# A change to a kernel

A Trainium2 kernel in raw Bass for eight cores. Each change is traced through the code before it is run; then its result is given, and at the end why.

## The inputs

From the reference program:

~~~python
kernel_name = 'mk_sandwich_d1_jaxref_1024_b5df21'
~~~

The reference program's inputs, by name, type and shape, before any split over the cores:

~~~text
L0_attn_x: float32 [4, 4096, 1024]
L0_attn_w_qkv: float32 [3072, 1024]
L0_attn_b_qkv: float32 [3072]
L0_attn_w_out: float32 [1024, 1024]
L0_attn_b_out: float32 [1024]
L0_attn_omega: float32 [2, 16, 64, 32]
L0_attn_quad_nodes: float32 [2]
L0_attn_quad_weights: float32 [2]
L0_ffn_rail_maker: float32 [4, 64, 16, 16]
L0_ffn_rail_up_proj: float32 [4, 64, 64, 16]
L0_ffn_w_cproj: float32 [1024, 16384]
~~~

## The kernel

This version passes the check below. Parts that the changes do not touch are left out, as marked.

~~~python
import numpy as np
from collections import Counter
from contextlib import ExitStack
import concourse.bass as bass
import concourse.mybir as mybir
from concourse.bass_utils import run_bass_kernel_spmd
F32 = mybir.dt.float32
BF16 = mybir.dt.bfloat16
AF = mybir.ActivationFunctionType
ALU = mybir.AluOpType
AP = bass.AP
B, T, DM = 4, 4096, 1024
NOWN = 2048
DB = 8
# ... lines 15 to 20 left out
NB, NC = 16, 8
NT = 16
NG = 16
STR = [(g, tb) for tb in range(4) for g in range(2)] + [(g, tb) for g in range(2, NG) for tb in range(4)]
# ... lines 25 to 38 stand in the diff
HEADS = ((0, 6), (6, 12), (12, 16))
def p_order(b):
# ... lines 41 to 50 left out
    own, inner, z_in = NC <= b < NB, a >= NC, z >= NC
# ... lines 52 to 102 left out
    own, inner = NC <= b < NB, a >= NC
# ... lines 104 to 120 left out
P_USE = [u for b in range(-1, NB + 1) for u in p_order(b)]
# ... lines 122 to 127 stand in the diff
    return 4 * b + j + 1
def nk_count(b, h):
    return 2 * b + h + 1 if b < NC else NC + b + 1
def build_nc():
# ... lines 132 to 139 left out
    bvo_row = dram_in("bvo_row", (1, 2 * DM))
# ... lines 141 to 157 left out
    with es:
        def sb(n, shp, dt):
            return es.enter_context(nc.sbuf_tensor(n, list(shp), dt))
# ... lines 161 to 164 left out
        sel2_bf = sb("sel2_bf", (128, 2), BF16)
# ... lines 166 to 173 stand in the diff
        cscale_sb = sb("cscale_sb", (128, 1), F32)
# ... lines 175 to 182 left out
        st2 = sb("st2", (128, 12), F32)
# ... lines 184 to 200 left out
        S = {s: es.enter_context(nc.semaphore("sem_" + s)) for s in SEMS}
        with nc.psum_tensor("psS", [128, 512], F32) as psS, \
             nc.psum_tensor("psX", [128, 1024], F32) as psX, \
             nc.psum_tensor("psF0", [128, 512], F32) as psF0, \
             nc.psum_tensor("psF1", [128, 512], F32) as psF1, \
             nc.psum_tensor("psP0", [128, 512], F32) as psP0, \
             nc.psum_tensor("psP1", [128, 512], F32) as psP1, \
             nc.psum_tensor("psP2", [128, 512], F32) as psP2:
            psF, psP = [psF0, psF1], [psP0, psP1, psP2]
        with nc.psum_tensor("ps_below", [128, 5 * 512], F32), \
             nc.psum_tensor("psPt0", [128, 1024], BF16) as psPt0, \
             nc.psum_tensor("psPt1", [128, 1024], BF16) as psPt1, \
             nc.psum_tensor("psPt2", [128, 1024], BF16) as psPt2:
            psPt = [psPt0, psPt1, psPt2]
# ... lines 215 to 217 left out
        def sba(n, shp, dt):
            return es_attn.enter_context(nc.sbuf_tensor(n, list(shp), dt))
        wk_bf = sba("wk_bf", (128, DB * 1024), BF16)
        wv_bf = sba("wv_bf", (128, DB * 1024), BF16)
        wq_bf = sba("wq_bf", (128, DB * 1024), BF16)
# ... lines 223 to 228 stand in the diff
        va = [sba("va0", (128, 2 * 1056), BF16), sba("va1", (128, 2 * 1056), BF16)]
        kT = [sba("kT0", (128, 2048), BF16), sba("kT1", (128, 2048), BF16)]
        pk = sba("pk", (128, 1024), F32)
        eK = sba("eK", (128, 1024), BF16)
        sK = sba("sK", (128, 1024), BF16)
# ... lines 234 to 244 left out
        kf = sbo("kf", (128, 2048), BF16)
        ctx = [sbo("ctx0", (128, DM), BF16), sbo("ctx1", (128, DM), BF16)]
        ctxT = [sbo("ctxT0", (128, DM), BF16), sbo("ctxT1", (128, DM), BF16)]
        Am = sbo("Am", (128, 2 * 1024), BF16)
        ao = [sbo("ao0", (128, 512), F32), sbo("ao1", (128, 512), F32)]
# ... lines 250 to 258 stand in the diff
        l3 = [sb("l3_%d" % i, (128, 4 * 1024), BF16) for i in range(2)]
# ... lines 260 to 264 left out
        def tensor_program(t):
            n = Counter()
            heldP, heldF = {}, {}
            def p_bank(use, freed, count):
                assert P_USE[n["P"]] == use
                n["P"] += 1
                k = P_BANK[use]
                if k in heldP:
                    t.wait_ge(S[heldP[k][0]], heldP[k][1])
                heldP[k] = (freed, count)
                return k
            def f_bank(use, freed, count):
# ... lines 277 to 281 left out
                heldF[k] = (freed, count)
                return psF[k]
            def turn(bank, src):
                for db in range(DB):
                    m = t.transpose(psPt[bank][:, db * 128:(db + 1) * 128],
# ... lines 287 to 302 stand in the diff
                bank = p_bank(("TL", 0, k), "a_tl", k + 1)
                t.wait_ge(S["v_lt"], k + 1)
                turn(bank, lnt[k % 2]).then_inc(S["p_tl"], 1)
            def proj(k, w, b, i, jj):
                for db in range(DB):
                    c = db * 1024 + (2 * i + jj) * 128
                    m = t.matmul(psP[k][:, jj * 256:(jj + 1) * 256], w[:, c:c + 128],
                                 AP(xT[b % 2], db * 128, [[2048, 128], [1024, 2], [1, 128]]),
                                 start=(db == 0), stop=(db == DB - 1))
                return m
            def proj_k(b, i, jj):
# ... lines 314 to 323 stand in the diff
                        t.wait_ge(S["dwk1"], 16)
                m = proj(P_BANK["K", b, i], wk_bf, b, i, jj)
                if jj:
                    m.then_inc(S["p_k"], 1)
            def proj_q(b, i, jj):
                if jj == 0:
                    p_bank(("Q", b, i), "a_zq", 4 * (b - NC) + i + 1)
                    if b == NC and i == 0:
                        t.wait_ge(S["dwq"], 16)
                m = proj(P_BANK["Q", b, i], wq_bf, b, i, jj)
                if jj:
                    m.then_inc(S["p_q"], 1)
# ... lines 336 to 355 stand in the diff
                for hf in halves:
                    for tt in range(2):
                        for q in range(4):
                            sc, c = (4 * hf + q) * 256 + tt * 128, 16 * hf + 8 * tt + 2 * q
                            m = t.matmul(ps[:, c:c + 2], sq[:, sc:sc + 128], sel2_bf[:, :],
                                         start=True, stop=True)
                m.then_inc(S["p_nk"], 1)
            def om_k(b, u):
                h, tt = u // 2, u % 2
                ps = f_bank(("MK", b, u), "v_znk", 4 * b + u + 1)
# ... lines 366 to 372 left out
            def norm_q(b):
                ps = f_bank(("NQ", b, 0), "v_nq", b - NC + 1)
                t.wait_ge(S["a_sqq"], 2 * (b - NC) + 2)
# ... lines 376 to 387 left out
            def spread_q(a, i):
                ps = f_bank(("BQ", a, i), "v_znq", 4 * (a - NC) + i + 1)
                t.wait_ge(S["a_rnq"], a - NC + 1)
                spread(ps, rnQ, i).then_inc(S["p_bq"], 1)
# ... lines 392 to 398 left out
            def om_q(a, i):
                ps = f_bank(("MQ", a, i), "a_fq", 4 * (a - NC) + i + 1)
                t.wait_ge(S["v_znq"], 4 * (a - NC) + i + 1)
# ... lines 402 to 408 stand in the diff
                    for hh in range(2):
                        kw = {} if hh == 0 else {"tile_position": (0, 64)}
                        kc = c * 1024 + p * 128 + hh * 64
                        vc = c * 1056 + (2 * p + hh) * 66
# ... lines 413 to 416 left out
                m.then_inc(S["p_S"], 1)
            def key_sums(a, c, chunks):
                n["ks"] += 1
                ps = f_bank(("KS", a, c), "v_ks", n["ks"])
# ... lines 421 to 426 left out
                m.then_inc(S["p_ks"], 1)
            def scores(a, c, h):
                k = 4 * (a - NC) + 2 * c + h
# ... lines 430 to 436 stand in the diff
                    for hh in range(2):
                        kw = {} if hh == 0 else {"tile_position": (64, 0)}
                        m = t.matmul(psX[:, hh * 512 + pp * 128:hh * 512 + pp * 128 + 128],
                                     kf[hh * 64:hh * 64 + 64, k0:k0 + 128],
                                     qf[hh * 64:hh * 64 + 64, s0:s0 + 128],
                                     start=True, stop=True, **kw)
                m.then_inc(S["p_x"], 1)
            def context(a, c, g):
                u = 6 * (a - NC) + 3 * c + g
                ps = psP[p_bank(("C", a, 3 * c + g), "v_ctx", u + 1)]
                t.wait_ge(S["v_A"], 4 * (a - NC) + 2 * c + (1 if g == 0 else 2))
                t.wait_ge(S["a_S"], 1 + 2 * (a - NC) + c)
                t.wait_ge(S["v_ks"], NC + 2 * (a - NC) + c)
                h0, h1 = HEADS[g]
                for p in range(h0 // 2, h1 // 2):
# ... lines 452 to 454 left out
                    for e in range(2):
                        ca = (p // 4) * 1024 + e * 512 + (p % 4) * 128
                        vc = c * 1056 + (2 * p + e) * 66
                        m = t.matmul(ps[:, o + 65 * e:o + 65 * e + 65], Am[:, ca:ca + 128],
                                     va[a % 2][:, vc:vc + 65], start=False, stop=(e == 1))
                m.then_inc(S["p_c"], 1)
# ... lines 461 to 478 stand in the diff
                else:
                    t.wait_ge(S["drt"], 32)
# ... lines 481 to 490 left out
            t.wait_ge(S["deye"], 16)
# ... lines 492 to 497 left out
            t.wait_ge(S["dcst"], 16 * 2)
# ... lines 499 to 571 left out
            for b in range(NC, NB):
                a, z = b - 1, b - 2
                inner, z_in = a >= NC, z >= NC
# ... lines 575 to 725 left out
            def late_tl(k):
                t.wait_ge(S["a_ge"], n["ra"])
                t.wait_ge(S["v_lt"], k + 1)
                turn(0, lnt[k % 2]).then_inc(S["p_tl"], 1)
                n["tl"] = k + 1
            def c_proj(T):
# ... lines 732 to 737 left out
                for cc in range(8):
                    if tt == 0 and cc % 4 == 0:
                        t.wait_ge(S["a_ge"], 2 * st + cc // 4 + 1)
                    for oh in range(2):
                        c = (T % 2) * 1024 + oh * 512
                        m = t.matmul(psB[:, c:c + 512],
                                     hb[st % 3][:, cc * 512 + tt * 128:cc * 512 + tt * 128 + 128],
# ... lines 745 to 754 stand in the diff
            n["tl"] = NA
# ... lines 756 to 763 left out
        def vector_program(v):
            def stats(dst, src, slot):
                v.bn_stats(st6[:, 12 * slot:12 * slot + 6], src[:, 0:512])
                v.bn_stats(st6[:, 12 * slot + 6:12 * slot + 12], src[:, 512:1024])
                v.drain()
                return v.bn_aggr(dst, st6[:, 12 * slot:12 * slot + 12])
            def ln1_stats(b, tt):
                v.wait_ge(S["dxl%d" % tt], 16 * (b + 1))
                stats(mv1[:, 2 * tt:2 * tt + 2], xl[tt], tt).then_inc(S["v_st1"], 1)
            def ln1_apply(b, tt):
                v.wait_ge(S["a_rs1"], b + 1)
                if b:
                    v.wait_ge(S["p_tx"], 2 * (b - 1) + tt + 1)
                v.tensor_scalar(lnx[tt][:, :], xl[tt][:, :], mv1[:, 2 * tt:2 * tt + 1],
                                rs1[:, 2 + tt:3 + tt], op0=ALU.subtract,
                                op1=ALU.mult).then_inc(S["v_lnx"], 1)
            def tx(b, tt):
                v.wait_ge(S["p_tx"], 2 * b + tt + 1)
                if b >= 2:
# ... lines 783 to 799 stand in the diff
                v.tensor_scalar(nrmK[:, c], psF[F_BANK["NK", b, h]][:, c],
                                1e-24, NSCALE, op0=ALU.max, op1=ALU.mult).then_inc(S["v_nk"], 1)
            def norm_q(b):
                v.wait_ge(S["p_nq"], b - NC + 1)
                v.tensor_scalar(nrmQ[:, :], psF[F_BANK["NQ", b, 0]][:, 0:256], 1e-24, NSCALE,
                                op0=ALU.max, op1=ALU.mult).then_inc(S["v_nq"], 1)
# ... lines 806 to 816 left out
            def zn_q(a, i):
                u = 4 * (a - NC) + i
                v.wait_ge(S["p_bq"], u + 1)
# ... lines 820 to 823 left out
            def feat_k(b, h):
                v.wait_ge(S["a_fk"], 2 * b + h + 1)
                if h == 0 and b >= 2:
                    v.wait_ge(S["p_S"], 2 * (b - 1))
                    v.wait_ge(S["p_ks"], b - 1 if b - 2 < NC else NC + 2 * (b - 1 - NC))
                v.tensor_scalar(eK[:, :], eK[:, :], E20, EM20, op0=ALU.min, op1=ALU.max)
                v.drain()
                v.tensor_tensor(AP(kT[b % 2], h * 512, [[2048, 128], [1024, 2], [1, 512]]),
                                AP(sK, 0, [[1024, 128], [512, 2], [1, 512]]),
                                AP(eK, 0, [[1024, 128], [512, 2], [1, 512]]),
                                op=ALU.mult).then_inc(S["v_fk"], 1)
            def feat_q(a, i):
                v.wait_ge(S["a_fq"], 4 * (a - NC) + i + 1)
                if a > NC and i == 0:
                    v.wait_ge(S["p_c"], 6 * (a - NC))
                e = eQ[:, (i % 2) * 512:(i % 2) * 512 + 512]
                s = sQ[:, (i % 2) * 512:(i % 2) * 512 + 512]
                v.tensor_scalar(e, e, E20, EM20, op0=ALU.min, op1=ALU.max)
                v.drain()
                v.tensor_tensor(qf[:, i * 512:i * 512 + 512], s, e,
                                op=ALU.mult).then_inc(S["v_fq"], 1)
# ... lines 845 to 851 left out
            def mask(a, c, h):
                k = 4 * (a - NC) + 2 * c + h
                v.wait_ge(S["p_x"], k + 1)
                if k >= 2:
                    v.wait_ge(S["p_c"], 6 * (a - NC) + 3 * (c - 1) + (2 if h == 0 else 3))
                v.tensor_tensor(AP(Am, h * 1024, [[2048, 128], [128, 8], [1, 128]]),
                                AP(psX, 0, [[1024, 128], [128, 8], [1, 128]]),
                                AP(tri_bf, 0, [[128, 128], [0, 8], [1, 128]]),
                                op=ALU.mult).then_inc(S["v_A"], 1)
            def context(a, c, g):
# ... lines 862 to 864 left out
                ps = psP[P_BANK["C", a, 3 * c + g]]
                v.wait_ge(S["p_c"], u + 1)
                if a > NC and g == 0:
                    v.wait_ge(S["p_tc"], 2 * (a - 1 - NC) + c + 1)
                v.tensor_scalar(dnm[:, 0:nh], AP(ps, 64, [[512, 128], [65, nh]]), 1e-6, None, op0=ALU.max)
                v.drain()
                v.reciprocal(dnm[:, 6:6 + nh], dnm[:, 0:nh])
                v.drain()
                v.tensor_tensor(AP(ctx[c], h0 * 64, [[DM, 128], [64, nh], [1, 64]]),
# ... lines 874 to 886 stand in the diff
            def out_resid(k):
                r = k % 2
                v.wait_ge(S["a_r2"], k + 1)
                v.wait_ge(S["dai%d" % r], 16 * (k // 2 + 1))
                v.wait_ge(S["dxt%d" % r], 16 * (k // 2 + 1))
                v.scalar_tensor_tensor(xt[r][:, :], ai[r][:, :], rs2[:, NT + k:NT + k + 1], xt[r][:, :],
                                       op0=ALU.mult, op1=ALU.add).then_inc(S["v_x1"], 1)
                v.tensor_tensor(cm2[:, k:k + 1], mv2[:, 2 * k:2 * k + 1], rs2[:, NT + k:NT + k + 1],
                                op=ALU.mult)
            def out_stats(k):
                v.drain()
                stats(mv3[:, 2 * (k % 2):2 * (k % 2) + 2], xt[k % 2], k % 2).then_inc(S["v_s3"], 1)
            def out_norm(k):
                tt = k % 2
                v.wait_ge(S["a_r3"], k + 1)
                if k >= 2:
                    v.wait_ge(S["p_tl"], k - 1)
                v.tensor_scalar(lnt[tt][:, :], xt[k % 2][:, :], mv3[:, 2 * tt:2 * tt + 1],
                                rs3[:, 2 + tt:3 + tt], op0=ALU.subtract,
                                op1=ALU.mult).then_inc(S["v_lt"], 1)
# ... lines 907 to 911 left out
                                op=ALU.mult).then_inc(S["v_rb"], 1)
# ... lines 913 to 919 stand in the diff
            ln1_stats(0, 1)
            ln1_apply(0, 0)
            ln1_apply(0, 1)
            tx(0, 0)
# ... lines 924 to 926 left out
            v.wait_ge(S["din"], 16 * 3)
            v.tensor_scalar(small_f[:, 0:3], qnw_sb[:, 0:3], 0.0, None, op0=ALU.max)
            v.drain()
            v.tensor_scalar(small_f[:, 3:6], small_f[:, 0:3], 2.0, 1e-18, op0=ALU.mult,
                            op1=ALU.max)
# ... lines 932 to 941 stand in the diff
            v.tensor_scalar(svecs[:, 6:9], small_f[:, 0:3], INV_SQRT32, None, op0=ALU.mult)
            v.drain()
            v.tensor_scalar(svecs[:, 9:12], svecs[:, 6:9], cscale_sb[:, 0:1], None,
                            op0=ALU.mult).then_inc(S["v_cst"], 1)
# ... lines 946 to 963 left out
# ... lines 964 to 975 stand in the diff
# ... lines 976 to 978 left out
# ... lines 979 to 993 stand in the diff
                a, z = b - 1, b - 2
                inner, nxt, z_in = a >= NC, b + 1 < NB, z >= NC
# ... lines 996 to 1008 stand in the diff
                    feat_q(a, 0)
                    zn_q(a, 2)
# ... lines 1011 to 1035 stand in the diff
                    mask(a, 1, 0)
# ... lines 1037 to 1046 left out
                if inner:
# ... lines 1048 to 1055 stand in the diff
                if inner:
# ... lines 1057 to 1083 stand in the diff
            mask(a, 1, 0)
            context(a, 0, 1)
# ... lines 1086 to 1101 stand in the diff
                r = tile % 4
# ... lines 1103 to 1105 left out
                v.tensor_tensor(oacc[:, c + h0:c + h1], oacc[:, c + h0:c + h1], x1t[r][:, h0:h1],
                                op=ALU.add).then_inc(S["v_fin"], 1)
            def last_bias(tile):
                r = tile % 4
                v.wait_ge(S["a_rf"], tile + 1)
                v.scalar_tensor_tensor(rsf[:, 8 + r:9 + r], smf[:, 4 + r:5 + r], rsf[:, 4 + r:5 + r],
                                       cm2[:, tile:tile + 1], op0=ALU.mult,
                                       op1=ALU.subtract).then_inc(S["v_nmf"], 1)
# ... lines 1114 to 1154 left out
        def scalar_program(a_):
            a = a_
            def rstd(ready, count, var, tmp, out, done, eps=EPS):
                a.wait_ge(S[ready], count)
                a.activation(tmp, var, AF.Ln, bias=EPS)
                a.drain()
                a.activation(out, tmp, AF.Exp, scale=-0.5).then_inc(S[done], 1)
            def ln1_rstd(b):
                rstd("v_st1", 2 * b + 2, AP(mv1, 1, [[4, 128], [2, 2]]), rs1[:, 0:2], rs1[:, 2:4], "a_rs1")
            def evict(z, ps, i, col):
                for jj in range(2):
                    c = i * 512 + jj * 256
                    m = a.activation(z[:, c:c + 256], ps[:, jj * 256:jj * 256 + 256], AF.Identity,
                                     bias=bqkv_sb[:, col + 2 * i + jj:col + 1 + 2 * i + jj])
# ... lines 1169 to 1177 stand in the diff
                    a.wait_ge(S["p_mk"], 4 * (b - 1) + 2 * (i // 2) + 2)
                evict(zK, psP[P_BANK["K", b, i]], i, 8).then_inc(S["a_zk"], 1)
            def evict_q(b, i):
                a.wait_ge(S["p_q"], 4 * (b - NC) + i + 1)
                if b > NC:
                    a.wait_ge(S["v_znq"], 4 * (b - NC - 1) + i + 1)
                evict(zQ, psP[P_BANK["Q", b, i]], i, 0).then_inc(S["a_zq"], 1)
            def square_k(b, j):
                a.drain()
                if b > NC:
                    a.wait_ge(S["p_nq"], b - NC)
# ... lines 1189 to 1192 left out
            def square_q(b, j):
                a.drain()
# ... lines 1195 to 1204 left out
            def inv_q(b):
# ... lines 1206 to 1208 left out
                a.activation(rnQ[:, :], nrmQ[:, :], AF.Exp, scale=-0.5,
                             bias=cst_b[:, 2:3]).then_inc(S["a_rnq"], 1)
            def feat_k(b, h):
                a.wait_ge(S["v_znk"], 4 * b + 2 * h + 2)
                if b or h:
                    a.wait_ge(S["v_fk"], 2 * b + h)
                w = 9 if b < NC else 6
                for r in range(2):
                    e, q, x = (AP(y, 32 * r, [[1024, 128], [64, 16], [1, 32]]) for y in (eK, sK, pk))
                    a.activation(e, x, AF.Exp, bias=svecs[:, 4 + r:5 + r], scale=svecs[:, 1 + r:2 + r])
                    m = a.activation(q, x, AF.Square, scale=svecs[:, w + 1 + r:w + 2 + r])
                m.then_inc(S["a_fk"], 1)
            def feat_q(q, i):
                u = 4 * (q - NC) + i
                r = slice((i % 2) * 512, (i % 2) * 512 + 512)
                a.wait_ge(S["p_mq"], u + 1)
                if u >= 2:
                    a.wait_ge(S["v_fq"], u - 1)
                ps = psF[F_BANK["MQ", q, i]]
# ... lines 1228 to 1252 stand in the diff
            def rstd3(k):
                tt = k % 2
                rstd("v_s3", k + 1, mv3[:, 2 * tt + 1:2 * tt + 2], rs3[:, tt:tt + 1],
                     rs3[:, 2 + tt:3 + tt], "a_r3")
            def rstd3_two(k):
                a.wait_ge(S["v_s3"], k + 2)
                a.activation(rs3[:, 0:2], AP(mv3, 1, [[4, 128], [2, 2]]), AF.Ln, bias=EPS)
                a.drain()
                a.activation(rs3[:, 2:4], rs3[:, 0:2], AF.Exp, scale=-0.5).then_inc(S["a_r3"], 2)
            def tl(k):
                a.wait_ge(S["p_tl"], k + 1)
                if k < 4:
                    if k:
                        a.wait_ge(S["dl3"], 16 * k)
                    a.copy(stg[:, :], psPt[P_BANK["TL", 0, k]][:, :]).then_inc(S["a_tl"], 1)
                else:
                    bank = P_BANK["TL", 0, k] if k < NA else 0
                    if k == 4:
                        a.wait_ge(S["p_v"], 4 * NB)
                    a.copy(l3[k // 4][:, (k % 4) * 1024:(k % 4) * 1024 + 1024],
                           psPt[bank][:, :]).then_inc(S["a_tl"], 1)
# ... lines 1274 to 1280 left out
                             AF.Gelu).then_inc(S["a_ge"], 1)
# ... lines 1282 to 1289 stand in the diff
            square_k(0, 0)
            a.wait_ge(S["v_sv"], 1)
            a.activation(small_f[:, 9:12], small_f[:, 3:6], AF.Ln)
            a.drain()
            a.activation(svecs[:, 0:3], small_f[:, 9:12], AF.Exp, scale=0.5)
            a.activation(small_f[:, 3:6], small_f[:, 6:9], AF.Ln)
            a.drain()
            a.activation(small_f[:, 0:3], small_f[:, 3:6], AF.Exp,
                         scale=0.25).then_inc(S["a_sv"], 1)
# ... lines 1299 to 1302 left out
            a.wait_ge(S["v_cst"], 1)
# ... lines 1304 to 1309 left out
            feat_k(0, 1)
            evict_k(1, 3)
# ... lines 1312 to 1328 stand in the diff
                square_k(b, 0)
                ln1_rstd(b + 1)
                evict_k(b, 2)
# ... lines 1332 to 1374 stand in the diff
                    tl(k - 1)
                feat_k(b, 1)
# ... lines 1377 to 1382 left out
                square_q(b, 0)
# ... lines 1384 to 1389 stand in the diff
                square_q(b, 1)
# ... lines 1391 to 1418 stand in the diff
            def last_rstd(tile):
# ... lines 1420 to 1423 left out
                a.drain()
                a.activation(rsf[:, r:r + 1], smf[:, 8 + r:9 + r], AF.Ln, bias=EPS, scale=1.0 / DM)
                a.drain()
# ... lines 1427 to 1450 left out
        def sync_program(s):
            for tt in range(2):
                s.dma_start(xl[tt][:, :], tok(x_carry, tt)).then_inc(S["dxl%d" % tt], 16)
            for sbuf, dr in ((qnw_sb, qnw_col), (bqkv_sb, bqkv_c), (cscale_sb, cscale)):
                s.dma_start(sbuf[:, :], dr[:, :]).then_inc(S["din"], 16)
            def x_load(b, tt):
                if b:
                    s.wait_ge(S["v_lnx"], 2 * (b - 1) + tt + 1)
                src = tok(x_carry, 2 * b + tt) if b < NC else tok(x_own, 2 * (b - NC) + tt)
# ... lines 1460 to 1473 stand in the diff
                    spill(b - 2, 3)
# ... lines 1475 to 1483 left out
            s.wait_ge(S["p_v"], 4 * NB)
# ... lines 1485 to 1488 left out
            s.wait_ge(S["v_lt"], NT)
# ... lines 1490 to 1506 left out
        def gpsimd_program(g):
# ... lines 1508 to 1510 left out
            g.dma_start(eye_bf[:, :], c_eye[:, :]).then_inc(S["deye"], 16)
# ... lines 1512 to 1515 left out
            for sbuf, dr in ((sel2_bf, c_sel2), (omega_bf, omega_bd)):
                g.dma_start(sbuf[:, :], dr[:, :]).then_inc(S["dcst"], 16)
            for j in range(2):
                g.dma_start(AP(wv_bf, j * 512, [[DB * 1024, 128], [1024, 8], [1, 512]]),
                            AP(wqkvT, 2048 + j * 512, [[3072, 128], [128 * 3072, 8], [1, 512]])
                            ).then_inc(S["dwv%d" % j], 16)
# ... lines 1522 to 1528 stand in the diff
            g.dma_start(dst, src).then_inc(S["dwq"], 16)
            g.dma_start(AP(wout_bf, 0, [[DB * 1024, 128], [1024, 8], [1, 1024]]),
                        AP(woutT, 0, [[1024, 128], [128 * 1024, 8], [1, 1024]])
                        ).then_inc(S["dwo"], 16)
# ... lines 1533 to 1536 left out
            def tile_in(k):
                r = k % 2
                if k >= 2:
                    g.wait_ge(S["v_x1"], k - 1)
# ... lines 1541 to 1543 left out
                if k >= 2:
                    g.wait_ge(S["dx1%d" % r], 16 * (k // 2))
                    g.wait_ge(S["v_lt"], k - 1)
# ... lines 1547 to 1588 left out
def stage_inputs(L0_attn_x, L0_attn_w_qkv, L0_attn_b_qkv, L0_attn_w_out,
# ... lines 1590 to 1596 left out
    bvo_row = np.ascontiguousarray(np.concatenate(
# ... lines 1598 to 1664 left out
~~~

## The check

Each version is built for the chip and then run in the instruction-level simulator with its race detector on. The run must end, and the outputs must be finite and agree with the reference within bounds. A version can fail by a data race, a semaphore race, a deadlock, NaN or inf, wrong values, a read of memory that it has not written, or a refusal by the build. The simulator fills memory that was never written with NaN and refuses most reads of bytes that still belong to an earlier tile. The race detector takes semaphore waits and drains, with what follows from them, as order. Queue order serves between TensorE's matmuls and transposes, except in the row-tile case below; on another engine it does not order a compute instruction's write after an earlier compute instruction's read, whatever the distance. It also counts as data races, when nothing orders them, two engines on one PSUM bank and 32-partition quadrant, reads included; two matmuls from different row tiles of one tiling mode into one bank and quadrant; and two Pool instructions in which different Q7 cores both read or both write the same 16 partitions, the cores being counted from each operand's start partition. A wait on an engine's compute instruction covers its earlier compute instructions. Most reads of SBUF or PSUM bytes last written under another tensor's name are refused, padding included.

## Change 1, to the kernel above

~~~diff
--- before.py
+++ after.py
@@ -25,14 +25,14 @@
 NSTR = len(STR)
 NA = 6
 SEMS = (
-    "din", "deye", "dcst", "dcs2", "dwk0", "dwk1", "dwv0", "dwv1", "dwq", "dwo", "drt", "dbf", "dlo",
+    "din", "deye", "dcst", "dcs2", "dwk0", "dwk1", "dwv0", "dwv1", "dwq", "dwo", "drt", "dbf",
     "dxl0", "dxl1", "dao0", "dao1", "dai0", "dai1", "dxt0", "dxt1", "dx10", "dx11", "dl3",
     "dwc0", "dwc1", "dlt", "dxr0", "dxr1", "dxr2", "dxr3", "dout",
-    "v_sv", "a_sv", "v_ini", "a_hi", "v_lo", "v_cst", "v_st1", "a_rs1", "v_lnx", "p_tx", "v_tx", "a_tx",
+    "v_sv", "a_sv", "v_ini", "v_cst", "v_st1", "a_rs1", "v_lnx", "p_tx", "v_tx", "a_tx",
     "p_k", "a_zk", "a_sqk", "p_nk", "v_nk", "a_rnk", "p_mk", "v_znk", "a_fk", "v_fk",
-    "p_tk", "v_tk", "p_q", "a_zq", "a_sqq", "p_nq", "v_nq", "a_rnq", "p_bq", "v_znq", "p_mq",
-    "a_fq", "v_fq", "p_v", "a_v", "p_S", "a_S", "p_ks", "v_ks", "p_x", "v_A", "p_c", "v_ctx",
-    "p_tc", "v_tc", "p_o", "a_o", "v_sh", "v_s2", "a_r2", "v_x1", "v_s3", "a_r3", "v_lt",
+    "p_tk", "a_tk", "p_q", "a_zq", "a_sqq", "p_nq", "v_nq", "a_rnq", "p_bq", "v_znq", "p_mq",
+    "a_fq", "v_fq", "p_v", "v_v", "p_S", "a_S", "p_ks", "v_ks", "p_x", "v_A", "p_c", "v_ctx",
+    "p_tc", "a_tc", "p_o", "v_o", "v_s2", "a_r2", "v_x1", "v_s3", "a_r3", "v_lt",
     "p_tl", "a_tl", "p_rb", "v_rb", "p_ra", "a_ge", "p_cp", "v_oa", "v_sm", "a_rf", "v_nmf",
     "a_ap", "v_fin",
 )
@@ -122,6 +122,12 @@
 F_USE = [u for b in range(NB + 1) for u in f_order(b)]
 P_BANK = {u: i % 3 for i, u in enumerate(P_USE)}
 F_BANK = {u: i % 2 for i, u in enumerate(F_USE)}
+def tx_done(b, tt):
+    if b < 2:
+        return "v_tx", 2 * b + tt + 1
+    if b <= NC:
+        return ("v_tx", b + 3) if tt == 0 else ("a_tx", b - 1)
+    return "a_tx", NC - 1 + 2 * (b - NC - 1) + tt + 1
 def v_count(b, j):
     if b < 2:
         return 4 * (j // 2) + 2 * b + j % 2 + 1
@@ -166,8 +172,6 @@
         eye_bf = sb("eye_bf", (128, 128), BF16)
         tri_bf = sb("tri_bf", (128, 128), BF16)
         diagmask_bf = sb("diagmask_bf", (128, 128), BF16)
-        biasrows = sb("biasrows", (2, 2 * DM), BF16)
-        ones2 = sb("ones2", (2, 128), BF16)
         onec = sb("onec", (128, 1), BF16)
         bqkv_sb = sb("bqkv_sb", (128, 16), F32)
         svecs = sb("svecs", (128, 12), F32)
@@ -223,6 +227,7 @@
         wout_bf = sba("wout_bf", (128, DB * 1024), BF16)
         xl = [sba("xl0", (128, DM), F32), sba("xl1", (128, DM), F32)]
         lnx = [sba("lnx0", (128, DM), BF16), sba("lnx1", (128, DM), BF16)]
+        bvo = sba("bvo", (128, 2 * DM), F32)
         xT = [sba("xT0", (128, 2048), BF16), sba("xT1", (128, 2048), BF16)]
         zK = sba("zK", (128, 2048), BF16)
         sq = sba("sq", (128, 2048), BF16)
@@ -250,9 +255,6 @@
         stg = sbo("stg", (128, DM), BF16)
         es_own.close()
         with nc.sbuf_tensor("rut_bf", [16, 16384], BF16) as rut_bf:
-            pass
-        with nc.sbuf_tensor("bvo_f", [1, 2 * DM], F32) as bvo_f, \
-             nc.sbuf_tensor("bvo_lo", [1, 2 * DM], BF16) as bvo_lo:
             pass
         es_attn.close()
         wc0 = sb("wc0", (128, 8 * 1024), BF16)
@@ -287,16 +289,15 @@
                                     src[:, db * 128:(db + 1) * 128], eye_bf[:, :])
                 return m
             def tx(b, tt):
-                freed = ("v_tx", 2 * b + tt + 1) if b <= NC else ("a_tx", 2 * (b - NC - 1) + tt + 1)
-                k = p_bank(("TX", b, tt), *freed)
+                k = p_bank(("TX", b, tt), *tx_done(b, tt))
                 t.wait_ge(S["v_lnx"], 2 * b + tt + 1)
                 turn(k, lnx[tt]).then_inc(S["p_tx"], 1)
             def tk(a, c):
-                k = p_bank(("TK", a, c), "v_tk", 2 * (a - NC) + c + 1)
+                k = p_bank(("TK", a, c), "a_tk", 2 * (a - NC) + c + 1)
                 t.wait_ge(S["v_fk"], 2 * a + 2)
                 turn(k, kT[a % 2][:, c * 1024:c * 1024 + 1024]).then_inc(S["p_tk"], 1)
             def tc(a, c):
-                k = p_bank(("TC", a, c), "v_tc", 2 * (a - NC) + c + 1)
+                k = p_bank(("TC", a, c), "a_tc", 2 * (a - NC) + c + 1)
                 t.wait_ge(S["v_ctx"], 6 * (a - NC) + 3 * c + 3)
                 turn(k, ctx[c]).then_inc(S["p_tc"], 1)
             def tl(k):
@@ -314,10 +315,9 @@
                 if jj == 0:
                     p_bank(("K", b, i), "a_zk", 4 * b + i + 1)
                     if i == 0:
-                        if b <= NC:
-                            t.wait_ge(S["v_tx"], 2 * b + 2)
-                        else:
-                            t.wait_ge(S["a_tx"], 2 * (b - NC))
+                        for tt in range(2):
+                            done, count = tx_done(b, tt)
+                            t.wait_ge(S[done], count)
                     if b == 0 and i == 0:
                         t.wait_ge(S["dwk0"], 16)
                     if b == 0 and i == 2:
@@ -336,20 +336,16 @@
             def proj_v(b, j, part):
                 oh, tt = j // 2, j % 2
                 if part == 0:
-                    p_bank(("V", b, j), "a_v", v_count(b, j))
+                    p_bank(("V", b, j), "v_v", v_count(b, j))
                     if b == 0 and tt == 0:
                         t.wait_ge(S["dwv%d" % oh], 16)
-                    if b == 0 and j == 0:
-                        t.wait_ge(S["a_hi"], 1)
-                        t.wait_ge(S["dlo"], 16)
                 ps = psP[P_BANK["V", b, j]]
                 for db in range(4 * part, 4 * part + 4):
-                    t.matmul(ps[:, :], xT[b % 2][:, tt * 1024 + db * 128:tt * 1024 + db * 128 + 128],
-                             wv_bf[:, db * 1024 + oh * 512:db * 1024 + oh * 512 + 512],
-                             start=(db == 0), stop=False)
+                    m = t.matmul(ps[:, :], xT[b % 2][:, tt * 1024 + db * 128:tt * 1024 + db * 128 + 128],
+                                 wv_bf[:, db * 1024 + oh * 512:db * 1024 + oh * 512 + 512],
+                                 start=(db == 0), stop=(db == 7))
                 if part:
-                    t.matmul(ps[:, :], ones2[:, :], biasrows[:, oh * 512:oh * 512 + 512],
-                             start=False, stop=True).then_inc(S["p_v"], 1)
+                    m.then_inc(S["p_v"], 1)
             def norm_k(b, h, halves):
                 ps = f_bank(("NK", b, h), "v_nk", nk_count(b, h))
                 t.wait_ge(S["a_sqk"], 2 * b + halves[-1] + 1)
@@ -402,7 +398,7 @@
                 om(ps, znQ, i).then_inc(S["p_mq"], 1)
             def state(a, c):
                 t.wait_ge(S["v_fk"], 2 * a + 2)
-                t.wait_ge(S["a_v"], v_count(a, 3))
+                t.wait_ge(S["v_v"], v_count(a, 3))
                 if a >= NC:
                     t.wait_ge(S["a_S"], 1 + 2 * (a - NC) + c)
                 for p in range(8):
@@ -430,7 +426,7 @@
                 if k:
                     t.wait_ge(S["v_A"], k)
                 t.wait_ge(S["v_fq"], 4 * (a - NC) + 2 * h + 2)
-                t.wait_ge(S["v_tk"], 2 * (a - NC) + c + 1)
+                t.wait_ge(S["a_tk"], 2 * (a - NC) + c + 1)
                 for pp in range(4):
                     s0 = (4 * h + pp) * 256 + c * 128
                     k0 = c * 1024 + (4 * h + pp) * 128
@@ -461,18 +457,17 @@
             def outp(a, j, part):
                 tt, oh = j // 2, j % 2
                 if part == 0:
-                    p_bank(("O", a, j), "a_o", 4 * (a - NC) + j + 1)
-                    t.wait_ge(S["v_tc"], 2 * (a - NC) + tt + 1)
+                    p_bank(("O", a, j), "v_o", 4 * (a - NC) + j + 1)
+                    t.wait_ge(S["a_tc"], 2 * (a - NC) + tt + 1)
                     if a == NC and j == 0:
                         t.wait_ge(S["dwo"], 16)
                 ps = psP[P_BANK["O", a, j]]
                 for db in range(4 * part, 4 * part + 4):
-                    t.matmul(ps[:, :], ctxT[tt][:, db * 128:db * 128 + 128],
-                             wout_bf[:, db * 1024 + oh * 512:db * 1024 + oh * 512 + 512],
-                             start=(db == 0), stop=False)
+                    m = t.matmul(ps[:, :], ctxT[tt][:, db * 128:db * 128 + 128],
+                                 wout_bf[:, db * 1024 + oh * 512:db * 1024 + oh * 512 + 512],
+                                 start=(db == 0), stop=(db == 7))
                 if part:
-                    t.matmul(ps[:, :], ones2[:, :], biasrows[:, 1024 + oh * 512:1536 + oh * 512],
-                             start=False, stop=True).then_inc(S["p_o"], 1)
+                    m.then_inc(S["p_o"], 1)
             def rails_build(r):
                 if r:
                     t.wait_ge(S["v_rb"], r)
@@ -745,10 +740,10 @@
                                      wcb[grp % 2][:, cc * 1024 + oh * 512:cc * 1024 + oh * 512 + 512],
                                      start=(cc == 0), stop=(cc == 7))
                 m.then_inc(S["p_cp"], 1)
-            t.wait_ge(S["a_o"], 4 * NC)
+            t.wait_ge(S["v_o"], 4 * NC)
             t.wait_ge(S["v_A"], 4 * NC)
             t.wait_ge(S["v_ctx"], 6 * NC)
-            t.wait_ge(S["v_tc"], 2 * NC)
+            t.wait_ge(S["a_tc"], 2 * NC)
             t.wait_ge(S["v_ks"], NC + 2 * NC - 1)
             t.wait_ge(S["a_fq"], 4 * NC)
             t.wait_ge(S["a_S"], 1 + 2 * NC - 1)
@@ -783,17 +778,15 @@
                     v.wait_ge(S["p_v"], v_count(b - 2, 3))
                 v.tensor_copy(xT[b % 2][:, tt * 1024:tt * 1024 + 1024],
                               psPt[P_BANK["TX", b, tt]][:, :]).then_inc(S["v_tx"], 1)
-            def tk(a, c):
-                v.wait_ge(S["p_tk"], 2 * (a - NC) + c + 1)
-                if a > NC:
-                    v.wait_ge(S["p_x"], 4 * (a - NC))
-                v.tensor_copy(kf[:, c * 1024:c * 1024 + 1024],
-                              psPt[P_BANK["TK", a, c]][:, :]).then_inc(S["v_tk"], 1)
-            def tc(a, c):
-                v.wait_ge(S["p_tc"], 2 * (a - NC) + c + 1)
-                if a > NC:
-                    v.wait_ge(S["p_o"], 4 * (a - 1 - NC) + 2 * c + 2)
-                v.tensor_copy(ctxT[c][:, :], psPt[P_BANK["TC", a, c]][:, :]).then_inc(S["v_tc"], 1)
+            def evict_v(b, j):
+                oh, tt = j // 2, j % 2
+                v.wait_ge(S["p_v"], v_count(b, j))
+                if b == 0 and j == 0:
+                    v.wait_ge(S["dbf"], 16)
+                v.tensor_tensor(AP(va[b % 2], tt * 1056 + oh * 528, [[2 * 1056, 128], [66, 8], [1, 64]]),
+                                AP(psP[P_BANK["V", b, j]], 0, [[512, 128], [64, 8], [1, 64]]),
+                                AP(bvo, oh * 512, [[2 * DM, 128], [64, 8], [1, 64]]),
+                                op=ALU.add).then_inc(S["v_v"], 1)
             def norm_k(b, h, halves):
                 c = slice(16 * halves[0], 16 * halves[-1] + 16)
                 v.wait_ge(S["p_nk"], nk_count(b, h))
@@ -874,13 +867,17 @@
                                 AP(ps, 0, [[512, 128], [65, nh], [1, 64]]),
                                 AP(dnm, 6, [[12, 128], [1, nh], [0, 64]]),
                                 op=ALU.mult).then_inc(S["v_ctx"], 1)
-            def o_stats(a, j):
+            def out_half(a, j):
                 hh, oh = 4 * (a - NC) + j, j % 2
                 k = hh // 2
-                v.wait_ge(S["a_o"], hh + 1)
-                if oh == 0 and k:
-                    v.drain()
-                v.bn_stats(st2[:, 6 * oh:6 * oh + 6], ao[oh][:, :]).then_inc(S["v_sh"], 1)
+                v.wait_ge(S["p_o"], hh + 1)
+                if hh >= 2:
+                    v.wait_ge(S["dao%d" % oh], 16 * k)
+                v.tensor_tensor(ao[oh][:, :], psP[P_BANK["O", a, j]][:, :],
+                                bvo[:, DM + oh * 512:DM + oh * 512 + 512],
+                                op=ALU.add).then_inc(S["v_o"], 1)
+                v.drain()
+                v.bn_stats(st2[:, 6 * oh:6 * oh + 6], ao[oh][:, :])
                 if oh:
                     v.drain()
                     v.bn_aggr(mv2[:, 2 * k:2 * k + 2], st2[:, 0:12]).then_inc(S["v_s2"], 1)
@@ -913,7 +910,6 @@
             v.memset(small_f[:, 0:12], 1.0)
             v.memset(cst_b[:, 0:1], EPS)
             v.memset(cst_b[:, 2:3], LN_NS_HALF)
-            v.memset(ones2[:, :], 1.0)
             v.memset(onec[:, :], 1.0)
             v.memset(kc_run[:, :], 0.0).then_inc(S["v_ini"], 1)
             ln1_stats(0, 0)
@@ -932,10 +928,6 @@
             v.tensor_scalar(svecs[:, 3:6], qnw_sb[:, 0:3], -1.0, None, op0=ALU.mult)
             v.tensor_scalar(small_f[:, 6:9], qnw_sb[:, 3:6], 0.0, 1e-18, op0=ALU.max,
                             op1=ALU.max).then_inc(S["v_sv"], 1)
-            v.wait_ge(S["dbf"], 16)
-            v.wait_ge(S["a_hi"], 1)
-            v.tensor_tensor(bvo_lo[:, :], bvo_f[:, :], biasrows[0:1, :],
-                            op=ALU.subtract).then_inc(S["v_lo"], 1)
             ln1_apply(1, 0)
             ln1_apply(1, 1)
             v.wait_ge(S["a_sv"], 1)
@@ -964,12 +956,19 @@
             norm_k(1, 1, (1,))
             ln1_apply(2, 0)
             ln1_apply(2, 1)
+            evict_v(0, 0)
+            evict_v(0, 1)
+            evict_v(1, 0)
             feat_k(1, 0)
             zn_k(1, 2)
+            evict_v(1, 1)
             zn_k(1, 3)
+            evict_v(0, 2)
+            evict_v(0, 3)
             tx(2, 0)
-            tx(2, 1)
+            evict_v(1, 2)
             feat_k(1, 1)
+            evict_v(1, 3)
             key_sums(0, 0, 1)
             for b in range(2, NC):
                 a = b - 1
@@ -979,15 +978,18 @@
                 zn_k(b, 0)
                 zn_k(b, 1)
                 ln1_apply(b + 1, 0)
+                evict_v(b, 0)
                 ln1_apply(b + 1, 1)
                 if 2 <= b < 6:
                     rails_build(b - 2)
+                evict_v(b, 1)
                 norm_k(b, 1, (1,))
+                feat_k(b, 0)
                 tx(b + 1, 0)
-                feat_k(b, 0)
+                evict_v(b, 2)
                 zn_k(b, 2)
                 zn_k(b, 3)
-                tx(b + 1, 1)
+                evict_v(b, 3)
                 key_sums(a, 0, b)
                 feat_k(b, 1)
             for b in range(NC, NB):
@@ -996,13 +998,8 @@
                 ks = NC + 2 * (a - NC)
                 k = b - NC - 2
                 if inner:
-                    tk(a, 0)
                     zn_q(a, 0)
                     zn_q(a, 1)
-                if z_in:
-                    tc(z, 1)
-                if inner:
-                    tk(a, 1)
                 if k >= 1:
                     out_norm(k - 1)
                 if inner:
@@ -1011,25 +1008,30 @@
                     feat_q(a, 1)
                     zn_q(a, 3)
                 if z_in:
-                    o_stats(z, 2)
+                    out_half(z, 2)
                 if nxt:
                     ln1_stats(b + 1, 0)
                 if inner:
                     feat_q(a, 2)
                 if z_in:
-                    o_stats(z, 3)
+                    out_half(z, 3)
                 norm_k(b, 0, (0, 1))
                 if inner:
+                    feat_q(a, 3)
+                evict_v(b, 0)
+                if inner:
                     mask(a, 0, 0)
-                    feat_q(a, 3)
                 zn_k(b, 0)
+                evict_v(b, 1)
                 zn_k(b, 1)
                 if inner:
                     mask(a, 0, 1)
+                evict_v(b, 2)
                 if nxt:
                     ln1_stats(b + 1, 1)
                 feat_k(b, 0)
                 zn_k(b, 2)
+                evict_v(b, 3)
                 zn_k(b, 3)
                 if inner:
                     context(a, 0, 0)
@@ -1048,8 +1050,6 @@
                     mask(a, 1, 1)
                 if nxt:
                     ln1_apply(b + 1, 1)
-                if inner:
-                    tc(a, 0)
                 feat_k(b, 1)
                 if k >= 0:
                     out_stats(k)
@@ -1057,27 +1057,24 @@
                     context(a, 1, 0)
                     context(a, 1, 1)
                     context(a, 1, 2)
-                    o_stats(a, 0)
+                    out_half(a, 0)
                     key_sums(a, 1, ks + 2)
                 norm_q(b)
                 if inner:
-                    o_stats(a, 1)
+                    out_half(a, 1)
             a, z = NB - 1, NB - 2
-            tk(a, 0)
             zn_q(a, 0)
             zn_q(a, 1)
-            tc(z, 1)
-            tk(a, 1)
             out_norm(5)
             feat_q(a, 0)
             zn_q(a, 2)
             feat_q(a, 1)
             zn_q(a, 3)
             mask(a, 0, 0)
-            o_stats(z, 2)
+            out_half(z, 2)
             feat_q(a, 2)
             feat_q(a, 3)
-            o_stats(z, 3)
+            out_half(z, 3)
             out_resid(6)
             mask(a, 0, 1)
             context(a, 0, 0)
@@ -1086,16 +1083,14 @@
             context(a, 0, 2)
             key_sums(a, 0, NC + 2 * (a - NC) + 1)
             mask(a, 1, 1)
-            tc(a, 0)
             context(a, 1, 0)
             context(a, 1, 1)
             context(a, 1, 2)
-            tc(a, 1)
             out_stats(6)
             out_resid(7)
             out_stats(7)
             for j in range(4):
-                o_stats(a, j)
+                out_half(a, j)
             out_norm(6)
             out_norm(7)
             def add_x1(tile, h0, h1):
@@ -1169,9 +1164,23 @@
                 return m
             def tx(b, tt):
                 a.wait_ge(S["p_tx"], 2 * b + tt + 1)
-                a.wait_ge(S["p_q" if b - 2 >= NC else "p_v"], 4 * (b - 2 - NC) + 4 if b - 2 >= NC else 4 * (b - 2) + 4)
+                if b - 2 >= NC:
+                    a.wait_ge(S["p_q"], 4 * (b - 2 - NC) + 4)
+                else:
+                    a.wait_ge(S["p_v"], v_count(b - 2, 3))
                 a.copy(xT[b % 2][:, tt * 1024:tt * 1024 + 1024],
                        psPt[P_BANK["TX", b, tt]][:, :]).then_inc(S["a_tx"], 1)
+            def tk(q, c):
+                a.wait_ge(S["p_tk"], 2 * (q - NC) + c + 1)
+                if q > NC:
+                    a.wait_ge(S["p_x"], 4 * (q - NC))
+                a.copy(kf[:, c * 1024:c * 1024 + 1024],
+                       psPt[P_BANK["TK", q, c]][:, :]).then_inc(S["a_tk"], 1)
+            def tc(q, c):
+                a.wait_ge(S["p_tc"], 2 * (q - NC) + c + 1)
+                if q > NC:
+                    a.wait_ge(S["p_o"], 4 * (q - 1 - NC) + 2 * c + 2)
+                a.copy(ctxT[c][:, :], psPt[P_BANK["TC", q, c]][:, :]).then_inc(S["a_tc"], 1)
             def evict_k(b, i):
                 a.wait_ge(S["p_k"], 4 * b + i + 1)
                 if b:
@@ -1228,25 +1237,12 @@
                 a.activation(eQ[:, r], ps[:, :], AF.Exp, bias=svecs[:, 3:4], scale=svecs[:, 0:1])
                 a.activation(sQ[:, r], ps[:, :], AF.Square,
                              scale=svecs[:, 6:7]).then_inc(S["a_fq"], 1)
-            def evict_v(b, j):
-                oh, tt = j // 2, j % 2
-                a.wait_ge(S["p_v"], v_count(b, j))
-                a.copy(AP(va[b % 2], tt * 1056 + oh * 528, [[2 * 1056, 128], [66, 8], [1, 64]]),
-                       AP(psP[P_BANK["V", b, j]], 0, [[512, 128], [64, 8], [1, 64]])
-                       ).then_inc(S["a_v"], 1)
             def state(count):
                 a.wait_ge(S["p_S"], count)
                 a.copy(AP(S_sb, 0, [[1056, 64], [132, 8], [1, 64]]),
                        AP(psS, 0, [[512, 64], [64, 8], [1, 64]]))
                 a.copy(AP(S_sb, 64 * 1056 + 66, [[1056, 64], [132, 8], [1, 64]]),
                        AP(psS, 64 * 512, [[512, 64], [64, 8], [1, 64]])).then_inc(S["a_S"], 1)
-            def evict_o(q, j):
-                hh, oh = 4 * (q - NC) + j, j % 2
-                a.wait_ge(S["p_o"], hh + 1)
-                if hh >= 2:
-                    a.wait_ge(S["v_sh"], hh - 1)
-                    a.wait_ge(S["dao%d" % oh], 16 * (hh // 2))
-                a.copy(ao[oh][:, :], psP[P_BANK["O", q, j]][:, :]).then_inc(S["a_o"], 1)
             def rstd2(k):
                 rstd("v_s2", k + 1, mv2[:, 2 * k + 1:2 * k + 2], rs2[:, k:k + 1],
                      rs2[:, NT + k:NT + k + 1], "a_r2")
@@ -1282,8 +1278,6 @@
             a.wait_ge(S["v_ini"], 1)
             a.activation(small_f[:, 9:12], small_f[:, 0:3], AF.Ln)
             ln1_rstd(0)
-            a.wait_ge(S["dbf"], 16)
-            a.copy(biasrows[0:1, :], bvo_f[:, :]).then_inc(S["a_hi"], 1)
             ln1_rstd(1)
             evict_k(0, 0)
             evict_k(0, 1)
@@ -1312,17 +1306,10 @@
             square_k(1, 1)
             inv_k(1, 0, (0,))
             ln1_rstd(2)
-            evict_v(0, 0)
-            evict_v(0, 1)
             feat_k(1, 0)
             inv_k(1, 1, (1,))
-            evict_v(1, 0)
-            evict_v(1, 1)
-            evict_v(0, 2)
-            evict_v(0, 3)
             feat_k(1, 1)
-            evict_v(1, 2)
-            evict_v(1, 3)
+            tx(2, 1)
             for b in range(2, NC):
                 evict_k(b, 0)
                 evict_k(b, 1)
@@ -1332,43 +1319,38 @@
                 evict_k(b, 3)
                 inv_k(b, 0, (0,))
                 square_k(b, 1)
-                evict_v(b, 0)
-                evict_v(b, 1)
                 feat_k(b, 0)
                 inv_k(b, 1, (1,))
-                evict_v(b, 2)
-                evict_v(b, 3)
+                tx(b + 1, 1)
                 feat_k(b, 1)
             for b in range(NC, NB):
                 q, z = b - 1, b - 2
                 inner, nxt, z_in = q >= NC, b + 1 < NB, z >= NC
                 k = b - NC - 2
                 evict_k(b, 0)
+                if inner:
+                    tk(q, 0)
                 evict_k(b, 1)
+                if z_in:
+                    tc(z, 1)
+                if inner:
+                    tk(q, 1)
                 square_k(b, 0)
                 if inner:
                     feat_q(q, 0)
                 evict_k(b, 2)
                 if inner:
                     feat_q(q, 1)
-                if z_in:
-                    evict_o(z, 2)
                 evict_k(b, 3)
                 square_k(b, 1)
                 if inner:
                     feat_q(q, 2)
-                if z_in:
-                    evict_o(z, 3)
-                evict_v(b, 0)
                 if inner:
                     feat_q(q, 3)
                 inv_k(b, 0, (0, 1))
                 if z_in:
                     rstd2(2 * (z - NC) + 1)
-                evict_v(b, 1)
                 feat_k(b, 0)
-                evict_v(b, 2)
-                evict_v(b, 3)
                 if nxt:
                     ln1_rstd(b + 1)
                 if 0 <= k - 1 < NA:
@@ -1384,6 +1366,8 @@
                 if nxt:
                     tx(b + 1, 0)
                 evict_q(b, 2)
+                if inner:
+                    tc(q, 0)
                 if nxt:
                     tx(b + 1, 1)
                 evict_q(b, 3)
@@ -1391,28 +1375,25 @@
                 if k >= 0:
                     rstd3(k)
                 if inner:
-                    evict_o(q, 0)
                     state(2 * q + 2)
-                    evict_o(q, 1)
                 inv_q(b)
                 if inner:
                     rstd2(2 * (q - NC))
             q, z = NB - 1, NB - 2
+            tk(q, 0)
+            tc(z, 1)
+            tk(q, 1)
             feat_q(q, 0)
             feat_q(q, 1)
-            evict_o(z, 2)
             feat_q(q, 2)
-            evict_o(z, 3)
             feat_q(q, 3)
             rstd2(2 * (z - NC) + 1)
             tl(NA - 1)
             state(2 * q + 1)
-            evict_o(q, 0)
-            evict_o(q, 1)
+            tc(q, 0)
             rstd2(2 * (q - NC))
+            tc(q, 1)
             rstd3_two(6)
-            evict_o(q, 2)
-            evict_o(q, 3)
             rstd2(NT - 1)
             gelu(0)
             gelu(1)
@@ -1460,14 +1441,12 @@
                 s.dma_start(xl[tt][:, :], src).then_inc(S["dxl%d" % tt], 16)
             def spill(a, j):
                 hh, oh = 4 * (a - NC) + j, j % 2
-                s.wait_ge(S["a_o"], hh + 1)
+                s.wait_ge(S["v_o"], hh + 1)
                 s.dma_start(AP(ao_dr, (hh // 2) * 128 * DM + oh * 512, [[DM, 128], [1, 512]]),
                             ao[oh][:, :]).then_inc(S["dao%d" % oh], 16)
-            s.dma_start(bvo_f[:, :], bvo_row[:, :]).then_inc(S["dbf"], 16)
             x_load(1, 0)
             x_load(1, 1)
-            s.wait_ge(S["v_lo"], 1)
-            s.dma_start(biasrows[1:2, :], bvo_lo[:, :]).then_inc(S["dlo"], 16)
+            s.dma_start(bvo[:, :], AP(bvo_row, 0, [[0, 128], [1, 2 * DM]])).then_inc(S["dbf"], 16)
             for b in range(NB):
                 if b - 2 >= NC:
                     spill(b - 2, 2)
@@ -1522,7 +1501,6 @@
             for sbuf, dr in ((tri_bf, c_tri), (diagmask_bf, c_diagmask), (selN_bf, c_selN),
                              (selT_bf, c_selT)):
                 g.dma_start(sbuf[:, :], dr[:, :]).then_inc(S["dcs2"], 16)
-            g.wait_ge(S["dlo"], 16)
             g.dma_start(rmt_bf[:, :], rmt[:, :]).then_inc(S["drt"], 16)
             g.dma_start(rut_bf[:, :], rut[:, :]).then_inc(S["drt"], 16)
             dst, src = wpart(wq_bf, 0, 0, 8)
~~~

### Trace

1. The diff, in order.
 - SEMS drops `dlo`, `a_hi`, `v_lo`, `v_tk`, `a_v`, `v_tc`, `a_o`, `v_sh`, and adds `a_tk`, `v_v`, `a_tc`, `v_o`.
 - `tx_done` is new and replaces the TX release counts.
 - `biasrows`, `ones2`, `bvo_f` and `bvo_lo` go; `bvo` (128 x 2048 F32) enters the attention scope after `lnx`.
 - PE: tk/tc/V/O releases are renamed, the bias matmuls go, and `proj_k`, `state`, `scores`, `outp` and the tail waits change.
 - Vector loses `tk`, `tc` and `o_stats`; it gains `evict_v` and `out_half` and is reordered.
 - Scalar loses `evict_v` and `evict_o`; it gains `tk`, `tc` and half of the `tx` calls.
 - Sync: `spill` waits on `v_o`, and `bvo` is loaded by a broadcast DMA.
 - Pool: `g.wait_ge(S["dlo"], 16)` goes.

2. Do the `tx_done` counts match the increments? Vector runs tx for (0,*) and (1,*), giving 1 to 4, then `tx(2, 0)` = 5, then `tx(b + 1, 0)` for b = 2..7, giving 6..11. The function gives b+3: 5 for b=2, 11 for b=8. Scalar runs `tx(2, 1)` = 1, then `tx(b + 1, 1)` for b = 2..7, giving 2..7; the function gives b-1, that is 1 and 7. For b=9 it gives 7+0+0+1 = 8 and 9, and for b=15, 20 and 21. The scalar loop runs both halves for 9..15. `proj_k` waits for both halves. The counts agree.

3. xT overwrite. Scalar `tx(2, 1)` waits `p_v` >= v_count(0,3) = 4+0+1+1 = 6; tx(3,1) waits v_count(1,3) = 8; for b=8 the count is 4*6+4 = 28. The old formula would have given 4 for b=2, where V(0,3) is sixth, so the new form is the one needed. For b >= 10 it waits `p_q`, as before. Closed.

4. `v_v` order. Vector evicts (0,0),(0,1),(1,0),(1,1),(0,2),(0,3),(1,2),(1,3), which v_count numbers 1..8; then 4b+j+1 in order. `state` waits v_count(a,3) of `v_v`. va is rewritten two blocks later after `p_v`, a PE wait that covers earlier PE reads, and the PE order is not altered. Closed.

5. Bias bytes. Who writes `bvo` before the first read? `s.dma_start(bvo[:, :], AP(bvo_row, 0, [[0, 128], [1, 2 * DM]]))` increments `dbf` by 16, and `evict_v(0, 0)` waits `dbf` >= 16. Every later reader, `out_half` included, is on Vector behind that wait. A repeated source is permitted by the Trainium skill's DMA page. The additions take one PSUM and one SBUF input on Vector, starting at partition 0, which is legal. V and O groups now end with `stop=(db == 7)`, and `m` is the db=7 matmul when part=1.

6. `out_half`. ao[oh] is rewritten once `dao` reaches 16*k: k earlier spills per half, so the count is right. `v.drain()` stands between the ao write and `bn_stats`, and also orders the prior `bn_aggr` read of st2 before its next write. The previous `bn_stats` read of the same ao half has a drain of the other half between. Sync spills after `v_o` hh+1. Closed.

7. tk and tc on Scalar. kf waits `p_x` >= 4(q-NC); ctxT waits `p_o` 4(q-1-NC)+2c+2. Call order in a trip is tk(q,0), tc(z,1), tk(q,1), later tc(q,0), so `a_tc` steps (q,0),(q,1) in order. Consumers `scores` and `outp` and the tail waits use the new names.

8. Can the moved waits close a cycle? In the inner loop Vector now runs `evict_v(b, 0)` before `mask(a, 0, 0)`. PE scores(a,0,1) needs that mask. If V(b,0) followed those scores on PE, a hang would result. In the passing version Scalar evicted V(b,0) before `feat_q(q, 3)`, while scores(a,0,1) waits `v_fq` 4(a-NC)+4, which needs that feat_q. So V(b,0) must precede them on PE, and this pair closes. For `evict_v(b, 1)` before `mask(a, 0, 1)`, and `evict_v(b, 3)` before zn_k(b,3), the PE order of that trip is left out. The printed lines show no contradiction.

9. First and steady trips. Scalar `tx(2, 1)` follows feat_k(1,1), which needs zn_k(1,3); Vector does that before `tx(2, 0)`. In steady trips Scalar tx(b+1,1) stands after inv_k(b,1), whose norm_k comes after `evict_v(b, 1)`; Vector's evict_v(b,2) and (b,3) do not wait on Scalar's feat_k(b,1), so Vector can free V banks meanwhile.

10. Tail. Scalar does tc(q,0), then rstd2(14) waits `v_s2` 15, then tc(q,1). out_half(a,1) needs `p_o` 30, and O(a,0), O(a,1) wait only `a_tc` 15. out_half(a,2) needs tc(q,1), which follows. The `out_stats(6)`, `out_resid(7)` and `out_stats(7)` before it need a_r2 8 and DMAs, not rstd3_two. A bank cycle would need O(a,1) exactly three uses after TC(a,1); the order is left out, but TC, O0, O1 adjacent gives two.

11. Late tensors. From wk on: wk, wv, wq, wout take 64 KiB, xl 8, lnx 4, then bvo at 76 to 84 KiB. wc0 lies on wk, and l3 on wv (guarded by `p_v` 4*NB). Whatever late tile lands on bvo must wait for the last out_half: gelu comes after rstd2(15), hence after `v_s2` 16; Vector's own late writes follow drains; a Sync load after `v_lt` NT follows too. The remaining late tiles and their loads are left out.

12. Removed `dlo` wait on Pool guarded bvo_f/bvo_lo under rut_bf; both tensors are gone, so its purpose is gone. Space: +8192 - 4096 - 256 = +3840 bytes per partition; the total cannot be formed.

13. Weighing. Counts, releases, drains and first writers agree everywhere printed. The remaining risks are a wait cycle through the unseen PE order, space, and late overlap with bvo. The riskiest new access is `evict_v` reading `bvo`, closed by `v.wait_ge(S["dbf"], 16)`. The forecast is a pass.

Verdict before the run: it passes the check (chance of passing: 80 in 100).

### Result

The version passed the check. It also gave the right result on a Trainium2 chip.

## Why change 1 passed

A near version deadlocked:

~~~text
DeadlockException: Deadlock detected!
simulate(): machine quiescent with 5 timeline(s) still parked — deadlock:
  Core 0: PE waits for ACT, ACT waits for PE.
  Core 0: PE is stuck at I-463 (EventSemaphore, just before kernel.py:310): sem_a_tx (Sem140) is 0 and must be >= 1. ACT I-14437 (TensorCopy, kernel.py:1171) would add 1, but comes 42 instructions after I-14395, where ACT is stuck; 19 more instructions would add to it.
  Core 0: ACT is stuck at I-14395 (EventSemaphore, just before kernel.py:1162): sem_p_k (Sem141) is 8 and must be >= 9. PE I-479 (Matmult, kernel.py:310) would add 1, but comes 16 instructions after I-463, where PE is stuck; 55 more instructions would add to it.
[cut]
~~~

From that version to this one:

~~~diff
--- before.py
+++ after.py
@@ -1310,4 +1310,5 @@
             inv_k(1, 1, (1,))
             feat_k(1, 1)
+            tx(2, 1)
             for b in range(2, NC):
                 evict_k(b, 0)
~~~

The riskiest point is block 2's xT, now filled by two engines: Vector copies half 0 with `tx(2, 0)` and Scalar half 1 with `tx(2, 1)`. For b=2 `tx_done` gives `v_tx` 5 and `a_tx` 1, and PE's `proj_k` waits for both before the first K projection of block 2.

Scalar must therefore copy half 1 before it enters the loop at b=2, whose first call, `evict_k(b, 0)`, waits `p_k` >= 4*2+0+1 = 9. The added line `tx(2, 1)` just before `for b in range(2, NC):` does that. Its own waits, `p_tx` >= 6 and `p_v` >= 6, need no K projection of block 2.

The near version lacks only that line. Its first `a_tx` increment then comes from `tx(b + 1, 1)` inside the b=2 trip, after `evict_k(b, 0)`. The message fits exactly: PE stands with `sem_a_tx` 0 and needs 1; ACT stands with `sem_p_k` 8 and needs 9, and ACT's increment lies 42 instructions beyond its wait. Each engine runs its stream in order, so neither moves. That cycle follows from the code, and the message names both ends. The check's pass and the chip run settle this version.

The trace in hindsight. Step 2 decided it: it counts `tx(2, 1)` as `a_tx` 1 and matches it to `proj_k`'s wait. Step 9 places the call before the loop, though neither says that `evict_k(2, 0)` would block without it.

Two false statements, both in step 10. The first: "O(a,0), O(a,1) wait only `a_tc` 15". `outp` also waits through `p_bank` for the bank's earlier holder, and PE's queue is in order; the step's last sentence itself turns to banks. The second is in that sentence: a bank cycle does not need O(a,1) "exactly three uses" after TC(a,1). At any distance of three or more, the use three after TC(a,1) takes its bank, and PE waits there for `a_tc` 16 no later than at O(a,1).

Steps 8 and 10 rested on left-out PE order, step 11 on left-out late tiles and loads, step 12 on a total that cannot be formed. The pass settles these doubts: no wait cycle, no race on `bvo`'s bytes seen, and it fits.

To carry over. When a copy is split between two engines, check that each engine issues its first share before its first wait on work that needs the whole buffer, especially in the trip just before a loop.
